# Start-up of the edge-sorting pipeline: record clearing and source-block preparation split so that chunk 0 can be scattered earlier

A Trainium2 kernel in raw Bass, reviewed for correctness before it was run.

## The reference

~~~python
import numpy as np
import jax
import jax.numpy as jnp
def _softmax(x, axis=-1):
    return jax.nn.softmax(x, axis=axis)
def _gelu(x):
    return jax.nn.gelu(x, approximate=True)
def _silu(x):
    return jax.nn.silu(x)
def _sigmoid(x):
    return jax.nn.sigmoid(x)
def _layernorm(x, axis=-1, eps=1e-05):
    m = jnp.mean(x, axis=axis, keepdims=True)
    v = jnp.var(x, axis=axis, keepdims=True)
    return (x - m) / jnp.sqrt(v + eps)
def _scatter_add(tgt, idx, src, axis=0):
    return tgt.at[idx].add(src)
def _segment_sum(src, seg, n):
    return jax.ops.segment_sum(src, seg, n)
kernel_name = 'mk_gnn_resnorm_d1_gnn_r32_bc97b8'
def setup_inputs(seed: int=0):
    np.random.seed(seed)
    _w = jnp.asarray
    def _rec_inputs():
        import jax
        import jax.numpy as jnp
        _gk = jax.random.key(seed)
        x = -0.000202 + 1 * jax.random.normal(jax.random.fold_in(_gk, 1), (3125, 128), jnp.float32)
        _s = jax.random.randint(jax.random.fold_in(_gk, 2), (50000,), 0, 3125, jnp.int32)
        _d = jax.random.randint(jax.random.fold_in(_gk, 3), (50000,), 0, 3125, jnp.int32)
        _loop = jnp.arange(3125, dtype=jnp.int32)
        src = jnp.concatenate([_s, _d, _loop])
        dst = jnp.concatenate([_d, _s, _loop])
        _o = jnp.argsort(dst, stable=True)
        src = src[_o]
        dst = dst[_o]
        edge_attr_16 = -1.40915e-05 + 1.00011 * jax.random.normal(jax.random.fold_in(_gk, 12), (103125, 16), jnp.float32)
        return (x, src, dst, edge_attr_16)
    x, src, dst, edge_attr_16 = _rec_inputs()
    def _L0_gnn_setup():
        import jax, jax.numpy as jnp
        import numpy as np
        N_NODES = 50000
        N_EDGES = 20000
        HIDDEN = 128
        EDGE_FEATS = 16
        NUM_LAYERS = 4
        NUM_GRAPHS = 64
        LN_EPS = 1e-05
        key = jax.random.key(seed)
        ks = jax.random.split(key, 12)
        s = 1.0 / np.sqrt(HIDDEN)
        se = 1.0 / np.sqrt(EDGE_FEATS)
        return {'x': jax.random.normal(ks[0], (N_NODES, HIDDEN), jnp.float32), 'batch_index': jnp.sort(jax.random.randint(ks[1], (N_NODES,), 0, NUM_GRAPHS)), 'edge_index': jax.random.randint(ks[2], (2, N_EDGES), 0, N_NODES), 'edge_attr': jax.random.normal(ks[3], (N_EDGES, EDGE_FEATS), jnp.float32), 'We': jax.random.uniform(ks[4], (EDGE_FEATS, HIDDEN), jnp.float32, -se, se), 'be': jax.random.uniform(ks[5], (HIDDEN,), jnp.float32, -se, se), 'W1': jax.random.uniform(ks[6], (NUM_LAYERS, HIDDEN, HIDDEN), jnp.float32, -s, s), 'b1': jax.random.uniform(ks[7], (NUM_LAYERS, HIDDEN), jnp.float32, -s, s), 'W2': jax.random.uniform(ks[8], (NUM_LAYERS, HIDDEN, HIDDEN), jnp.float32, -s, s), 'b2': jax.random.uniform(ks[9], (NUM_LAYERS, HIDDEN), jnp.float32, -s, s), 'ln_g': jnp.ones((NUM_LAYERS, HIDDEN), jnp.float32), 'ln_b': jnp.zeros((NUM_LAYERS, HIDDEN), jnp.float32)}
    _L0_gnn_all = _L0_gnn_setup()
    _L0_gnn_in = {k: v for k, v in _L0_gnn_all.items() if k in ('We', 'be', 'W1', 'b1', 'W2', 'b2', 'ln_g', 'ln_b')}
    del _L0_gnn_all
    return {'x': x, 'src': src, 'dst': dst, 'edge_attr_16': edge_attr_16, 'L0_gnn_We': _L0_gnn_in['We'], 'L0_gnn_be': _L0_gnn_in['be'], 'L0_gnn_W1': _L0_gnn_in['W1'], 'L0_gnn_b1': _L0_gnn_in['b1'], 'L0_gnn_W2': _L0_gnn_in['W2'], 'L0_gnn_b2': _L0_gnn_in['b2'], 'L0_gnn_ln_g': _L0_gnn_in['ln_g'], 'L0_gnn_ln_b': _L0_gnn_in['ln_b']}
def reference(x, src, dst, edge_attr_16, L0_gnn_We, L0_gnn_be, L0_gnn_W1, L0_gnn_b1, L0_gnn_W2, L0_gnn_b2, L0_gnn_ln_g, L0_gnn_ln_b):
    import jax
    import jax.numpy as jnp
    def _L0_gnn_ref(x, batch_index, edge_index, edge_attr, We, be, W1, b1, W2, b2, ln_g, ln_b):
        import jax, jax.numpy as jnp
        import numpy as np
        N_NODES = 50000
        N_EDGES = 20000
        HIDDEN = 128
        EDGE_FEATS = 16
        NUM_LAYERS = 4
        NUM_GRAPHS = 64
        LN_EPS = 1e-05
        n = x.shape[0]
        src, dst = (edge_index[0], edge_index[1])
        ea = edge_attr @ We + be
        h = x
        for l in range(W1.shape[0]):
            m = jax.nn.relu(h[src] + ea)
            agg = jax.ops.segment_sum(m, dst, num_segments=n)
            z = h + agg
            z = jax.nn.relu(z @ W1[l] + b1[l]) @ W2[l] + b2[l]
            mu = jnp.mean(z, axis=-1, keepdims=True)
            var = jnp.var(z, axis=-1, keepdims=True)
            z = (z - mu) / jnp.sqrt(var + LN_EPS) * ln_g[l] + ln_b[l]
            h = jax.nn.relu(z) + h
        return h
    edge_index = jnp.stack([src, dst])
    batch0 = jnp.zeros((3125,), jnp.int32)
    x = _layernorm(x + _L0_gnn_ref(x, batch0, edge_index, edge_attr_16, L0_gnn_We, L0_gnn_be, L0_gnn_W1, L0_gnn_b1, L0_gnn_W2, L0_gnn_b2, L0_gnn_ln_g, L0_gnn_ln_b), axis=-1)
    return x
_drawn_inputs = setup_inputs
def setup_inputs(seed=0):
    import zlib
    import numpy as np
    out = dict(_drawn_inputs(seed))
    spreads = {'L0_gnn_ln_g': (1.0, 0.2), 'L0_gnn_ln_b': (0.0, 0.1)}
    factors = {'L0_gnn_b1': 8.0, 'L0_gnn_b2': 8.0}
    for name, (base, spread) in spreads.items():
        noise = np.random.default_rng([zlib.crc32(name.encode()), seed]).standard_normal(out[name].shape)
        drawn = base * np.exp(spread * noise) if base else spread * noise
        out[name] = jnp.asarray(drawn.astype(out[name].dtype))
    for name, factor in factors.items():
        out[name] = (out[name] * factor).astype(out[name].dtype)
    return out
~~~

## The kernel before

This version passed the check below.

Parts that the change does not touch are left out, as marked.

~~~python
import concourse.bass as bass
from concourse import mybir
from contextlib import ExitStack
F32 = mybir.dt.float32
BF16 = mybir.dt.bfloat16
FP8 = mybir.dt.float8e4
U8 = mybir.dt.uint8
I32 = mybir.dt.int32
ALU = mybir.AluOpType
ACT = mybir.ActivationFunctionType
AX = mybir.AxisListType
NODES, HID = 3125, 128
EDGES, FEATS = 103125, 16
LAYERS = 4
EPS = 1e-5
P = 128
NB = 125
BLOCKS = NODES // NB
BPG = 5
GROUPS = BLOCKS // BPG
GN = NB * BPG
GF = BPG * HID
GA, GB = 3 * NB, 2 * NB
EPP = 29
CE = P * EPP
CHUNKS = -(-EDGES // CE)
TAIL0 = EDGES - CE
OVERLAP = (CHUNKS - 1) * CE - TAIL0
DIRECT = 6
SORTED = EPP - DIRECT
SPARE = 1
FILLED = BLOCKS + SPARE
FETCHED = SPARE + DIRECT
TILES = FILLED + DIRECT
SLOTS = P * TILES
SORT_SLOTS = P * FILLED
ROWS = SORT_SLOTS + P * SORTED
REC = 20
TB = 4
BATCHES = -(-TILES // TB)
ACT_BATCHES = BLOCKS // TB
RING = 4
FIRST_PART = 17
AHEAD = 2
WIN = 128
ZW = NODES + WIN
WINDOWS = -(-NODES // WIN)
PAIRS = CHUNKS // 2
STACK = 6 * FEATS
NO_BLOCK, NOWHERE = 31.0, -1.0e6
# ... lines 51 to 61 left out
def gnn_kernel(nc, x, src, dst, attr, we, be, w1, b1, w2, b2, ln_g, ln_b, out):
    ctx = ExitStack()
    with ctx:
        def sb(name, shape, dt=F32):
            return ctx.enter_context(nc.sbuf_tensor(name, shape, dt))
        def sem(name):
            return ctx.enter_context(nc.semaphore(name))
        table = nc.dram_tensor("table", (NODES, HID), F32, kind="Internal").ap()
        records = nc.dram_tensor("records", (CHUNKS * ROWS, REC), F32, kind="Internal").ap()
        stacks = nc.dram_tensor("stacks", (CHUNKS, STACK, SLOTS), BF16, kind="Internal").ap()
        picks = nc.dram_tensor("picks", (CHUNKS, NB, BLOCKS * P), U8, kind="Internal").ap()
# ... lines 73 to 104 left out
        EC = CHUNKS * EPP
# ... lines 106 to 154 left out
        z_cols = sb("z_cols", [P, ZW])
        after_ranks = meta[:, :, :].rearrange("p e w -> p (e w)")
        rest = [after_ranks[0:NB, n * GF:(n + 1) * GF] for n in range(2)]
        hid = after_ranks[:, 2 * GF:2 * GF + GN]
        zn = [tmp_a[0:NB, 0:GF], tmp_b[0:NB, 0:GF]]
        stats = sb("stats", [NB, BPG, 6])
        mv = [sb(f"mv{n}", [NB, BPG, 2]) for n in range(2)]
        std = [sb(f"std{n}", [NB, BPG]) for n in range(2)]
        rstd = [sb(f"rstd{n}", [NB, BPG]) for n in range(2)]
        shift = [sb(f"shift{n}", [NB, BPG]) for n in range(2)]
        g_attr = rec[0][:, :, :].rearrange("p t w -> p (t w)")[:, 0:EPP * FEATS]
        g_src = sb("g_src", [P, 1], I32)
        g_dst = sb("g_dst", [P, 1])
        g_feat = sb("g_feat", [P, FEATS])
        g_cols = sb("g_cols", [FEATS, P])
        g_rows = gath[0][:, 0:HID]
        g_msg = msg[0][:, 0:HID]
        g_hot = hot[0][:, 0, :]
        psum = ctx.enter_context(nc.psum_tensor("psum", [P, 8 * 512], F32))
        bank = lambda n, m=1: psum[:, n * 512:(n + m) * 512]
        p_hid, p_z2, p_tr = bank(0, 2), [bank(2, 2), bank(4, 2)], bank(6, 2)
        p_win = [bank(4), bank(5)]
        p_before = [bank(6), bank(7)]
        s_const = sem("consts_made")
        s_zero = sem("zeros_made")
        s_ends = sem("ends_loaded")
        s_x = sem("x_loaded")
        s_we = sem("we_loaded")
        s_par = sem("params_loaded")
        s_cleared = sem("records_cleared")
        s_prep = sem("prep_steps")
        s_prep_pe = sem("prep_products")
        s_masked = sem("overlap_masked")
        s_attr = [sem(f"attr_loaded{n}") for n in range(2)]
        s_rank = sem("rank_steps")
        s_tot = sem("totals_ready")
        s_pre = sem("totals_before")
        s_row = sem("rows_ready")
        s_scat = [sem(f"records_scattered{n}") for n in range(2)]
        s_slot = sem("slots_loaded")
        s_slotfree = sem("slots_used")
        s_unp = sem("unpack_steps")
        s_stackrows = sem("stack_rows_ready")
        s_local = sem("locals_ready")
        s_bc = sem("locals_spread")
# ... lines 200 to 252 left out
        table_view = table.rearrange("(c b p) f -> c p b f", p=NB, b=BPG)
        rec_view = records.rearrange("(k r) w -> k r w", r=ROWS)
        def blocks(ap):
            return ap.rearrange("p (b f) -> p b f", b=BPG)
        def apart(eng):
            eng.sem_inc(s_apart, 1)
        def flat_free(a):
            return a[:, :, :].rearrange("p b t -> p (b t)")
        def flat(a):
            return a.rearrange("(o n) -> o n", o=1)
        def attr_of(k):
            if isinstance(k, int) and k == CHUNKS - 1:
                a = attr[TAIL0:EDGES, :]
            else:
                a = attr[bass.ds(k * CE, CE), :]
            return a.rearrange("(p t) f -> p t f", t=EPP)
        blk = ctx.enter_context(nc.Block())
        @blk.sync
        def _(sp):
            for rows, e in ((dst_i, dst), (src_i, src)):
                last = (CHUNKS - 1) * EPP
                sp.dma_start(rows[:, 0:last].rearrange("p (k t) -> p k t", t=EPP),
                             e[0:(CHUNKS - 1) * CE].rearrange("(k p t) -> p k t", p=P, t=EPP)).then_inc(s_ends, 16)
                sp.dma_start(rows[:, last:EC], e[TAIL0:EDGES].rearrange("(p t) -> p t", t=EPP)).then_inc(s_ends, 16)
            for n in range(2):
                sp.dma_start(rec[n][:, :, 0:FEATS], attr_of(n)).then_inc(s_attr[n], 16)
            for c in range(GROUPS):
                sp.dma_start(blocks(x_rows[:, c, :]), x_view[c]).then_inc(s_x, 16)
            sp.dma_start(be_all[:, :], flat(be).to_broadcast((NB, HID))).then_inc(s_x, 16)
            sp.dma_start(we_f[:, :], we).then_inc(s_we, 16)
            for n in range(STACK // FEATS):
                sp.dma_start(we_rows[n * FEATS:(n + 1) * FEATS, 0, :], we).then_inc(s_we, 16)
            sp.wait_ge(s_zero, 1)
            sp.dma_start(rec_view[:, 0:SORT_SLOTS, :].rearrange("k (p j) w -> p k (j w)", p=P),
                         zeros[:, :].unsqueeze(1).to_broadcast((P, CHUNKS, FILLED * REC))).then_inc(s_cleared, 16)
            sp.dma_start(w12[:, :].rearrange("p (l n) -> p l n", l=LAYERS)[:, :, 0:HID], w1.rearrange("l k n -> k l n")).then_inc(s_par, 16)
            sp.dma_start(w12[:, :].rearrange("p (l n) -> p l n", l=LAYERS)[:, :, HID:2 * HID], w2.rearrange("l k n -> k l n")).then_inc(s_par, 16)
            with nc.allow_non_contiguous_dma(reason="512 biases, once"):
                sp.dma_start(b1_cols[:, :], b1.rearrange("l n -> n l")).then_inc(s_par, 16)
            sp.dma_start(b2_rows[:, :], b2.rearrange("(o l) n -> o (l n)", o=1).to_broadcast((3, LAYERS * HID))).then_inc(s_par, 16)
            for rows, par in ((g_all, ln_g), (b_all, ln_b)):
                sp.dma_start(rows[:, :], par.rearrange("(o l) n -> o (l n)", o=1).to_broadcast((NB, LAYERS * HID))).then_inc(s_par, 16)
            def store_table(first):
                for c in range(GROUPS):
                    sp.wait_ge(s_tab, first + c + 1)
                    sp.dma_start(table_view[c], blocks(tab_rows[:, c, :])).then_inc(s_table, 16)
            store_table(0)
            def read_slots(k, s, use):
                sp.wait_ge(s_slotfree, k + 1)
                sp.wait_ge(s_attr[s], use * 16)
                sp.wait_ge(s_row, k + 1)
                sp.dma_start(slots[:, FILLED:TILES, :], rec[s][:, SORTED:EPP, :]).then_inc(s_slot, 16)
                sp.wait_ge(s_scat[s], use * (16 * SORTED))
                sp.dma_start(slots[:, 0:FILLED, :].rearrange("p j w -> p (j w)"),
                             rec_view[bass.ds(k, 1), 0:SORT_SLOTS, :].rearrange("o (p j) w -> p (o j w)", p=P)).then_inc(s_slot, 16)
            with sp.Fori(0, PAIRS - 2) as i:
                for s in range(2):
# ... lines 310 to 346 left out
        def _(pool):
            G = nc.gpsimd
            G.memset(zeros[:, :], 0.0).then_inc(s_zero, 1)
            G.iota(iota_i[:, :], pattern=[[1, P]], base=0, channel_multiplier=0)
            G.iota(part_i[:, :], pattern=[[0, 1]], base=0, channel_multiplier=1)
            G.iota(base_i, pattern=[[ROWS, CHUNKS], [0, EPP]], base=0, channel_multiplier=0)
            G.iota(lost_i[:, :], pattern=[[P, SORTED]], base=0, channel_multiplier=1)
            G.memset(ident[:, :], 0.0)
            G.memset(ones[:, :], 1.0).then_inc(s_const, 1)
            pool.wait_ge(s_const, 1)
            G.affine_select(out=ident[:, :], in_=ident[:, :], compare_op=ALU.not_equal, fill=1.0,
                            base=0, pattern=[[-1, P]], channel_multiplier=1)
            G.affine_select(out=before_f[:, :], in_=ones[:, :], compare_op=ALU.is_gt, fill=0.0,
                            base=0, pattern=[[1, P]], channel_multiplier=-1).then_inc(s_const, 1)
            last = slice((CHUNKS - 1) * EPP, EC)
            def mask(ap, fill):
                return G.affine_select(out=ap, in_=ap, compare_op=ALU.is_ge, fill=fill,
                                       base=-OVERLAP, pattern=[[1, EPP]], channel_multiplier=EPP)
            pool.wait_ge(s_masked, 1)
            mask(meta[:, last, 1], 0.0)
            mask(dst_f[:, last], NOWHERE).then_inc(s_masked, 1)
            pool.wait_ge(s_masked, 3)
            mask(block_f[:, last], NO_BLOCK).then_inc(s_masked, 1)
            pool.wait_ge(s_cleared, 16)
            def scatter_records(s, tiles):
                for t in tiles:
                    G.indirect_dma_start(out=records, out_offset=bass.IndirectOffsetOnAxis(ap=row_i[s][:, t:t + 1], axis=0),
                                         in_=rec[s][:, t, :], in_offset=None).then_inc(s_scat[s], 16)
            def records_there(k, s, use):
                pool.wait_ge(s_attr[s], use * 16)
                pool.wait_ge(s_row, k + 1)
                apart(pool)
            def scatter_and_gather(k, s, use, use_before):
                records_there(k, s, use)
                scatter_records(s, range(0, FIRST_PART))
                pool.wait_ge(s_table, 16 * GROUPS)
                gather_spare(1 - s, use_before)
                scatter_records(s, range(FIRST_PART, SORTED))
            def gather_spare(s, use):
                pool.wait_ge(s_staged[s], use)
                apart(pool)
                for t in range(FETCHED):
                    G.indirect_dma_start(out=gath[s][:, t * HID:(t + 1) * HID], out_offset=None, in_=table,
                                         in_offset=bass.IndirectOffsetOnAxis(ap=spare_now[s][:, t:t + 1], axis=0),
                                         ).then_inc(s_gath[s], 16)
            records_there(0, 0, 1)
            scatter_records(0, range(SORTED))
            with pool.Fori(0, PAIRS - 1) as i:
                scatter_and_gather(i * 2 + 1, 1, i + 1, i + 1)
                scatter_and_gather(i * 2 + 2, 0, i + 2, i + 1)
            scatter_and_gather(CHUNKS - 1, 1, PAIRS, PAIRS)
            gather_spare(1, PAIRS)
            pool.wait_ge(s_flag, 1)
            flag = pool.value_load(flag_i[0:1, 0:1])
            with pool.Fori(0, LAYERS) as l:
                with pool.If(0 < flag):
                    with pool.Fori(0, EC) as n:
                        pool.wait_ge(s_gtile, l * EC + n + 1)
                        apart(pool)
                        G.indirect_dma_start(out=g_rows, out_offset=None, in_=table,
                                             in_offset=bass.IndirectOffsetOnAxis(ap=g_src[:, 0:1], axis=0)).then_inc(s_ggath, 16)
                n = (l + 1) * GROUPS
                for c in range(GROUPS + 2):
                    if c < GROUPS:
                        pool.wait_ge(s_h, n + c - GROUPS + 1)
                        G.tensor_tensor(out=tab_rows[:, c, :], in0=h_rows[:, c, :], in1=be_wide[:, :], op=ALU.add).then_inc(s_tab, 1)
                    if 1 <= c <= GROUPS:
                        cols = slice((c - 1) * GF, c * GF)
                        pool.wait_ge(s_parts, n + max(c - 2, 0))
                        pool.wait_ge(s_part1, n - GROUPS + c)
                        G.tensor_tensor(out=rest[c % 2][:, :], in0=tab_rows[:, c - 1, :], in1=parts[:, 0, cols], op=ALU.subtract).then_inc(s_rest, 1)
                    if c >= 2:
                        cols = slice((c - 2) * GF, (c - 1) * GF)
                        pool.wait_ge(s_part2, n - GROUPS + c - 1)
                        G.tensor_tensor(out=parts[:, 2, cols], in0=rest[(c - 1) % 2][:, :], in1=parts[:, 1, cols], op=ALU.subtract).then_inc(s_parts, 1)
                with pool.If(l < LAYERS - 1):
                    pool.wait_ge(s_table, (l + 2) * (16 * GROUPS))
                    apart(pool)
                    with pool.Fori(0, PAIRS) as i:
                        for s in range(2):
                            gather_spare(s, (l + 1) * PAIRS + i + 1)
# ... lines 428 to 432 left out
        def _(act):
            S = nc.scalar
# ... lines 435 to 443 left out
            def save_chunk(k, s):
                for b in range(4):
                    act.wait_ge(s_strp, k * 4 + b + 1)
                    lo, hi = b * 8, min(b * 8 + 8, TILES)
                    S.copy(stack_now[s][:, lo * P:hi * P], bank(2 + b % 2).bitcast(BF16)[0:STACK, 0:(hi - lo) * P]).then_inc(s_stc, 1)
                act.wait_ge(s_stc, (k + 1) * 4)
                act.dma_start(stacks[bass.ds(k, 1)].rearrange("o a b -> (o a) b"), stack_now[s][:, :]).then_inc(s_saved, 16)
# ... lines 451 to 466 left out
            def normalize(c, count, z, to):
                act.wait_ge(s_scale, count)
                for b in range(BPG):
                    row = slice(b * HID, (b + 1) * HID)
                    last = S.activation(to[:, row], z[:, row], ACT.Identity, bias=shift[c % 2][:, b:b + 1], scale=rstd[c % 2][:, b:b + 1])
                last.then_inc(s_norm, 1)
            stage(0, 0)
            with act.Fori(0, LAYERS) as l:
# ... lines 475 to 518 left out
        def _(dve):
            V = nc.vector
            TT = V.tensor_tensor
# ... lines 522 to 526 left out
            V.memset(most[:, :], 0.0)
            V.memset(block_all[:, EC:], NO_BLOCK)
            dve.sem_inc(s_slotfree, 1)
            dve.sem_inc(s_savefree, 2)
            dve.sem_inc(s_left, 1)
            dve.sem_inc(s_added, 2)
            dve.sem_inc(s_gfree, 1)
            dve.sem_inc(s_gz, 1)
            dve.wait_ge(s_const, 2)
            V.tensor_copy(iota_f[:, :], iota_i[:, :])
            V.tensor_copy(part_f[:, :], part_i[:, :])
            V.tensor_copy(base_f[:, :], tmp_i[:, :])
            V.tensor_copy(ident_b[:, :], ident[:, :])
            V.tensor_copy(lost_f[:, :], lost_i[:, :])
            prep(V.tensor_copy(before[:, :], before_f[:, :]))
            dve.wait_ge(s_ends, 64)
            prep(V.tensor_copy(dst_f[:, :], dst_i[:, :]))
            by_chunk = lambda a: a.rearrange("p (k t) -> p k t", t=EPP)
            V.tensor_reduce(ends[:, 0, :], by_chunk(dst_f[:, :]), axis=AX.X, op=ALU.min)
            prep(V.tensor_reduce(ends[:, 1, :], by_chunk(dst_f[:, :]), axis=AX.X, op=ALU.max))
            dve.wait_ge(s_prep_pe, 1)
            V.tensor_reduce(span[:, 0:1], bank(0)[0:CHUNKS, 0:P], axis=AX.X, op=ALU.min)
            prep(V.tensor_reduce(span[:, 1:2], bank(0)[0:CHUNKS, P:2 * P], axis=AX.X, op=ALU.max))
            prep(TT(out=span[:, 2:3], in0=span[:, 1:2], in1=span[:, 0:1], op=ALU.subtract))
            dve.wait_ge(s_prep_pe, 2)
            V.tensor_copy(first_i[:, :], bank(1)[0:1, 0:CHUNKS])
            prep(V.tensor_copy(first_row[:, :], bank(1)[0:1, 0:2 * CHUNKS]))
            dve.wait_ge(s_prep_pe, 3)
            prep(V.tensor_copy(first_all[:, :], bank(0)[:, 0:CHUNKS]))
            V.memset(meta[:, :, 3], 0.0)
            prep(V.scalar_tensor_tensor(out=meta[:, :, 1].rearrange("p (k t) -> p k t", t=EPP), in0=by_chunk(dst_f[:, :]), scalar=1.0,
                                        in1=first_all[:, :].unsqueeze(2).to_broadcast((P, CHUNKS, EPP)), op0=ALU.add, op1=ALU.subtract))
            dve.sem_inc(s_masked, 1)
            prep(V.tensor_copy(tmp_a[:, :], src_i[:, :]))
            prep(V.tensor_scalar(tmp_i[:, :], tmp_a[:, :], 1.0 / NB, 0.5 / NB - 0.5, ALU.mult, ALU.add))
            prep(V.tensor_copy(block_f[:, :], tmp_i[:, :]))
            prep(V.scalar_tensor_tensor(out=tmp_a[:, :], in0=block_f[:, :], scalar=-float(NB), in1=tmp_a[:, :], op0=ALU.mult, op1=ALU.add))
            prep(V.tensor_scalar(tmp_b[:, :], tmp_a[:, :], 0.0, None, ALU.is_lt))
            prep(V.scalar_tensor_tensor(out=tmp_b[:, :], in0=tmp_a[:, :], scalar=float(NB), in1=tmp_b[:, :], op0=ALU.is_ge, op1=ALU.subtract))
            TT(out=block_f[:, :], in0=block_f[:, :], in1=tmp_b[:, :], op=ALU.add)
            prep(V.scalar_tensor_tensor(out=tmp_a[:, :], in0=tmp_b[:, :], scalar=-float(NB), in1=tmp_a[:, :], op0=ALU.mult, op1=ALU.add))
            dve.wait_ge(s_masked, 2)
            V.tensor_copy(meta[:, :, 2].bitcast(I32), src_i[:, :])
            V.tensor_scalar(meta[:, :, 0], tmp_a[:, :], 1.0, None, ALU.add).then_inc(s_masked, 1)
            dve.wait_ge(s_masked, 4)
            OWN_STEPS, RANK_STEPS = 2, 15
            rank = Chain(dve, s_rank)
            def rank_own(k):
                rank.at(k * RANK_STEPS)
                rank(TT(out=own[:, :, :], in0=block_all[:, bass.ds(k * EPP, SORTED)].unsqueeze(1).to_broadcast((P, BLOCKS, SORTED)),
                        in1=iota_f[:, 0:BLOCKS].unsqueeze(2).to_broadcast((P, BLOCKS, SORTED)), op=ALU.is_equal))
                rank(V.tensor_tensor_scan(flat_free(run), flat_free(goes_on), flat_free(own), 0.0, ALU.mult, ALU.add))
                dve.sem_inc(s_tot, 1)
            def rank_blocks(k):
                rank.at(k * RANK_STEPS + OWN_STEPS)
                dve.wait_ge(s_pre, 2 * k + 1)
                rank(TT(out=rank_w[:, :, :], in0=run[:, :, :], in1=p_before[0][:, 0:BLOCKS].unsqueeze(2).to_broadcast((P, BLOCKS, SORTED)), op=ALU.add))
                rank(TT(out=rank_w[:, :, :], in0=rank_w[:, :, :], in1=own[:, :, :], op=ALU.mult))
            def rank_over(k):
                rank(V.tensor_reduce(rank1[:, :], rank_w[:, :, :].rearrange("p b t -> p t b"), axis=AX.X, op=ALU.add))
                rank(V.tensor_scalar(over[:, :], rank1[:, :], float(P + 1), None, ALU.is_ge))
                rank(V.tensor_tensor_scan(over_run[:, :], ones[:, 0:SORTED], over[:, :], 0.0, ALU.mult, ALU.add))
                dve.sem_inc(s_tot, 1)
            def rank_rows(k, s):
                edges = bass.ds(k * EPP, SORTED)
                dve.wait_ge(s_pre, 2 * k + 2)
                V.tensor_scalar(tile_f[:, :], block_f[:, edges], -1.0, float(BLOCKS), ALU.mult, ALU.add)
                rank(V.scalar_tensor_tensor(out=rr[:, :], in0=over_run[:, :], scalar=p_before[1][:, 0:1], in1=rank1[:, :], op0=ALU.add, op1=ALU.subtract))
                TT(out=tile_f[:, :], in0=tile_f[:, :], in1=over[:, :], op=ALU.mult)
                rank(TT(out=rr[:, :], in0=rr[:, :], in1=over[:, :], op=ALU.mult))
                TT(out=tile_f[:, :], in0=tile_f[:, :], in1=block_f[:, edges], op=ALU.add)
                rank(TT(out=rr[:, :], in0=rr[:, :], in1=rank1[:, :], op=ALU.add))
                TT(out=most[:, :], in0=most[:, :], in1=rr[:, :], op=ALU.max)
                V.tensor_scalar(bad_f[:, :], rr[:, :], float(P + 1), None, ALU.is_ge)
                rank(V.scalar_tensor_tensor(out=row_f[:, :], in0=rr[:, :], scalar=float(FILLED), in1=tile_f[:, :], op0=ALU.mult, op1=ALU.add))
                V.scalar_tensor_tensor(out=bad_f[:, :], in0=rank1[:, :], scalar=1.0, in1=bad_f[:, :], op0=ALU.is_lt, op1=ALU.add)
                rank(V.tensor_scalar(up[:, :], row_f[:, :], -1.0, float(SORT_SLOTS + FILLED), ALU.mult, ALU.add))
                V.tensor_scalar(row_f[:, :], row_f[:, :], -float(FILLED), None, ALU.add)
                rank(TT(out=up[:, :], in0=up[:, :], in1=lost_f[:, :], op=ALU.add))
# ... lines 606 to 610 left out
            UNPACK_STEPS = 4
            unp = Chain(dve, s_unp)
            def unpack_chunk(k, s):
# ... lines 614 to 619 left out
                V.tensor_copy(local_b[:, :], slots[:, 0:BLOCKS, FEATS]).then_inc(s_local, 1)
                V.tensor_copy(spare_now[s][:, :], slots[:, BLOCKS:TILES, FEATS + 2].bitcast(I32)).then_inc(s_staged[s], 1)
                unp(V.tensor_copy(stack(0), feat))
                unp(TT(out=a_left[:, :, :], in0=feat, in1=stack(0), op=ALU.subtract))
                V.tensor_copy(stack(1), stack(0))
                V.tensor_copy(stack(2), stack(0))
                unp(V.tensor_copy(stack(3), a_left[:, :, :]))
                V.tensor_copy(stack(4), stack(3))
                unp(TT(out=stack(5), in0=a_left[:, :, :], in1=stack(3), op=ALU.subtract))
                dve.sem_inc(s_stackrows, 1)
                V.tensor_copy(targets[:, bass.ds(k * TILES, TILES)], slots[:, :, FEATS + 1])
                V.tensor_copy(spare_src[:, bass.ds(k * FETCHED, FETCHED)], slots[:, BLOCKS:TILES, FEATS + 2].bitcast(I32)).then_inc(s_slotfree, 1)
                for b in range(7):
                    lo, hi = b * 4 * P, min(b * 4 + 4, BLOCKS) * P
                    dve.wait_ge(s_bc, k * 7 + b + 1)
                    apart(dve)
                    V.tensor_scalar(pick_now[s][:, lo:hi], bank(4 + b % 2)[0:NB, 0:hi - lo], part1[0:NB, 0:1], None, ALU.is_equal,
                                    saturate=False).then_inc(s_pick, 1)
                assert unp.n == UNPACK_STEPS
            V.tensor_scalar(iota1[:, :], iota_f[:, :], 1.0, None, ALU.add)
            prep(V.tensor_scalar(part1[:, :], part_f[:, :], 1.0, None, ALU.add))
            for k in range(2):
                rank_own(k)
                rank_blocks(k)
                rank_over(k)
                rank_rows(k, k)
            dve.wait_ge(s_we, 16 * (1 + STACK // FEATS))
            wr = we_rows
            prep(V.tensor_copy(we_stack[:, :], wr[:, 0, :]))
            prep(V.tensor_copy(wr[:, 1, :], we_stack[:, :]))
            prep(TT(out=wr[:, 3, :], in0=wr[:, 0, :], in1=wr[:, 1, :], op=ALU.subtract))
            prep(V.tensor_copy(we_stack[:, :], wr[:, 3, :]))
            prep(V.tensor_copy(wr[:, 2, :], we_stack[:, :]))
            prep(TT(out=wr[:, 3, :], in0=wr[:, 3, :], in1=wr[:, 2, :], op=ALU.subtract))
            for part in range(3):
                V.memset(part_sel[:, part:part + 1], 0.0)
            prep(V.tensor_scalar(part_sel[:, 3:4], part_f[0:STACK, :], 0.0, None, ALU.mult))
            for part, rows in enumerate(((0, 3, 5), (1, 4), (2,))):
                for r in rows:
                    prep(V.tensor_scalar(part_sel[:, 3:4], part_f[0:STACK, :], float(r * FEATS), None, ALU.is_ge))
                    prep(V.scalar_tensor_tensor(out=part_sel[:, 3:4], in0=part_f[0:STACK, :], scalar=float((r + 1) * FEATS),
                                                in1=part_sel[:, 3:4], op0=ALU.is_lt, op1=ALU.mult))
                    prep(TT(out=part_sel[:, part:part + 1], in0=part_sel[:, part:part + 1], in1=part_sel[:, 3:4], op=ALU.add))
            prep(V.tensor_scalar(wr[:, 0, :], wr[:, 1, :], part_sel[:, 0:1], None, ALU.mult))
            prep(V.scalar_tensor_tensor(out=wr[:, 0, :], in0=wr[:, 2, :], scalar=part_sel[:, 1:2], in1=wr[:, 0, :], op0=ALU.mult, op1=ALU.add))
            prep(V.scalar_tensor_tensor(out=we_stack[:, :], in0=wr[:, 3, :], scalar=part_sel[:, 2:3], in1=wr[:, 0, :], op0=ALU.mult, op1=ALU.add))
            dve.wait_ge(s_x, 16 * (GROUPS + 1))
            prep(V.tensor_copy(be_wide[:, :].rearrange("p (b f) -> p b f", b=BPG), be_all[:, :].unsqueeze(1).to_broadcast((NB, BPG, HID))))
            for c in range(GROUPS):
                cols = slice(c * GF, (c + 1) * GF)
                V.tensor_copy(h_rows[:, c, :], x_rows[:, c, :])
                TT(out=tab_rows[:, c, :], in0=x_rows[:, c, :], in1=be_wide[:, :], op=ALU.add).then_inc(s_tab, 1)
                dve.wait_ge(s_tab, c + 1)
                prep(V.tensor_copy(parts[:, 0, cols], tab_rows[:, c, :]))
                prep(TT(out=zn[1], in0=tab_rows[:, c, :], in1=parts[:, 0, cols], op=ALU.subtract))
                prep(V.tensor_copy(parts[:, 1, cols], zn[1]))
                TT(out=parts[:, 2, cols], in0=zn[1], in1=parts[:, 1, cols], op=ALU.subtract).then_inc(s_parts, 1)
                dve.wait_ge(s_parts, c + 1)
            def one_hot(k, c, b):
# ... lines 679 to 704 left out
            def edge_chunk(k, s, c, use):
# ... lines 706 to 712 left out
                add_window(s, c, node)
            left, high = tmp_a[0:3, 0:LAYERS * HID], tmp_b[0:3, 0:LAYERS * HID]
            V.memset(ones_b[:, :], 1.0)
            for n in range(3):
                V.tensor_scalar(part_is[:, n:n + 1], part_f[0:3, :], float(n), None, ALU.is_equal)
            dve.wait_ge(s_par, 16 * 6)
            prep(V.tensor_copy(b2_parts[:, :], b2_rows[:, :]))
            prep(V.tensor_copy(high, b2_parts[:, :]))
            prep(TT(out=left, in0=b2_rows[:, :], in1=high, op=ALU.subtract))
            V.tensor_scalar(b2_rows[:, :], high, part_is[:, 0:1], None, ALU.mult)
            prep(V.tensor_copy(b2_parts[:, :], left))
            prep(V.tensor_copy(high, b2_parts[:, :]))
            prep(TT(out=left, in0=left, in1=high, op=ALU.subtract))
            prep(V.scalar_tensor_tensor(out=b2_rows[:, :], in0=high, scalar=part_is[:, 1:2], in1=b2_rows[:, :], op0=ALU.mult, op1=ALU.add))
            prep(V.scalar_tensor_tensor(out=b2_parts[:, :], in0=left, scalar=part_is[:, 2:3], in1=b2_rows[:, :], op0=ALU.mult, op1=ALU.add))
            dve.wait_ge(s_zc, GROUPS)
            rank_own(2)
            with dve.Fori(0, PAIRS - 1) as i:
                for s in range(2):
                    k = i * 2 + s
                    unpack_chunk(k, s)
                    one_hot(k, k, 0)
                    rank_blocks(k + 2)
                    rank_over(k + 2)
                    one_hot(k, k, 1)
                    rank_rows(k + 2, s)
                    for b in range(2, BATCHES):
                        if b == 4:
                            node = first_node(k)
                        if b == 5:
                            rank_own(k + 3)
                        one_hot(k, k, b)
# ... lines 745 to 772 left out
            UPD_STEPS = 4
            def by_layer(ap, l):
                return ap[:, bass.ds(l * HID, HID)].unsqueeze(1).to_broadcast((NB, BPG, HID))
            def statistics(z, c):
# ... lines 777 to 780 left out
                for b in range(BPG):
                    last = V.bn_aggr(mv[c % 2][:, b, :], stats[:, b, :])
                last.then_inc(s_var, 1)
            def scale(c, count):
                dve.wait_ge(s_std, count)
                upd(V.reciprocal(rstd[c % 2][:, :], std[c % 2][:, :]))
                V.scalar_tensor_tensor(out=shift[c % 2][:, :], in0=mv[c % 2][:, :, 0], scalar=-1.0, in1=rstd[c % 2][:, :],
                                       op0=ALU.mult, op1=ALU.mult).then_inc(s_scale, 1)
            with dve.Fori(0, LAYERS) as l:
                with dve.If(0 < flag):
# ... lines 791 to 795 left out
                    with dve.Fori(0, CHUNKS) as k:
                        dve.wait_ge(s_gattr, (l * CHUNKS + k + 1) * 16)
                        apart(dve)
                        with dve.Fori(0, EPP) as t:
# ... lines 800 to 803 left out
                            V.tensor_copy(g_dst[:, :], dst_f[:, bass.ds(at, 1)])
                            V.tensor_copy(g_src[:, :], src_i[:, bass.ds(at, 1)]).then_inc(s_gtile, 1)
                            dve.wait_ge(s_gtr, n + 1)
                            V.tensor_copy(g_cols[:, :], bank(0)[0:FEATS, 0:P]).then_inc(s_gcols, 1)
# ... lines 808 to 854 left out
        def _(pe):
            T = nc.tensor
            def transpose_h(rows):
                for b in range(BPG):
                    last = T.transpose(p_tr[:, b * HID:b * HID + NB], rows[:, b * HID:(b + 1) * HID], ident[0:NB, 0:NB])
                last.then_inc(s_htr, 1)
            pe.wait_ge(s_const, 2)
            pe.wait_ge(s_prep, 3)
# ... lines 863 to 881 left out
            def unpack_products(k):
                pe.wait_ge(s_local, k + 1)
                for b in range(7):
                    if b >= 2:
                        pe.wait_ge(s_pick, k * 7 + b - 1)
                    for j in range(b * 4, min(b * 4 + 4, BLOCKS)):
                        last = T.matmul(bank(4 + b % 2)[:, (j % 4) * P:(j % 4 + 1) * P], local_b[:, j:j + 1].to_broadcast((P, P)),
                                        ident_b[:, :], start=True, stop=True)
                    last.then_inc(s_bc, 1)
                pe.wait_ge(s_stackrows, k + 1)
                for b in range(4):
                    if b >= 2:
                        pe.wait_ge(s_stc, k * 4 + b - 1)
                    for j in range(b * 8, min(b * 8 + 8, TILES)):
                        last = T.transpose(bank(2 + b % 2).bitcast(BF16)[0:STACK, (j % 8) * P:(j % 8 + 1) * P],
                                           stack_rows[:, j, :], ident_b[:, :])
                    last.then_inc(s_strp, 1)
            pe.sem_inc(s_sc, RING)
            def sums(b, s, parts_base):
# ... lines 901 to 903 left out
                for j in range(b * TB, min((b + 1) * TB, TILES)):
# ... lines 905 to 909 left out
                    last = T.matmul(to, stack_now[s][:, j * P:(j + 1) * P], we_stack[:, :], start=(j >= BLOCKS), stop=True)
                last.then_inc(s_sum, 1)
            def scatter(b, s, c):
                pe.wait_ge(s_hot, c * BATCHES + b + 1)
# ... lines 914 to 917 left out
                for j in range(b * TB, min((b + 1) * TB, TILES)):
                    m = j - b * TB
                    last = T.matmul(p_win[s][:, 0:WIN], msg[b % RING][:, m * HID:(m + 1) * HID], hot[b % RING][:, m, :],
                                    start=(j == 0), stop=(j == TILES - 1))
                last.then_inc(s_sc, 1)
            def edge_chunk(s, c, parts_base=None, next_loaded=None):
                for b in range(BATCHES):
# ... lines 925 to 960 left out
            with pe.Fori(0, LAYERS) as l:
                with pe.If(0 < flag):
                    for c in range(GROUPS):
                        pe.wait_ge(s_gz, l * GROUPS + c + 1)
                        for b in range(BPG):
                            last = T.transpose(p_tr[:, b * HID:b * HID + NB], h_rows[:, c, b * HID:(b + 1) * HID], ident[0:NB, 0:NB])
                        last.then_inc(s_gtrh, 1)
                    with pe.Fori(0, EC) as t:
                        n = l * EC + t
# ... lines 970 to 975 left out
                        with pe.Fori(0, WINDOWS) as w:
                            pe.wait_ge(s_ghot, n * WINDOWS + w + 1)
                            T.matmul(p_win[0][:, 0:WIN], g_msg, g_hot, start=True, stop=True).then_inc(s_gwin, 1)
                    pe.wait_ge(s_gadd, (l + 1) * (EC * WINDOWS))
                    apart(pe)
                def hidden(c):
# ... lines 982 to 992 left out
                for c in range(GROUPS):
# ... lines 994 to 998 left out
                    for b in range(BPG):
                        T.matmul(z[:, b * HID:(b + 1) * HID], ones_b[:, :], b2_parts[:, bass.ds(l * HID, HID)], start=True, stop=False)
                        last = T.matmul(z[:, b * HID:(b + 1) * HID], hid[:, b * NB:(b + 1) * NB], w_now[:, HID:2 * HID],
                                        start=False, stop=True)
                    last.then_inc(s_z2p, 1)
                    if c + 1 < GROUPS:
                        hidden(c + 1)
# ... lines 1006 to 1022 left out
_INS = ["x", "src", "dst", "edge_attr_16", "L0_gnn_We", "L0_gnn_be", "L0_gnn_W1", "L0_gnn_b1", "L0_gnn_W2", "L0_gnn_b2",
        "L0_gnn_ln_g", "L0_gnn_ln_b"]
def kernel(**inputs):
# ... lines 1026 to 1031 left out
    for name in _INS:
        a = _np.ascontiguousarray(inputs[name])
        arrays[f"in_{name}"] = a
        args.append(nc.dram_tensor(f"in_{name}", a.shape, _mybir.dt.from_np(a.dtype), kind="ExternalInput").ap())
    args.append(nc.dram_tensor("out", (NODES, HID), F32, kind="ExternalOutput").ap())
# ... lines 1037 to 1040 left out
~~~

## The change

The change shortens the path to the first record scatter. Clearing of the DRAM record slots is split into chunks 0–1 and the rest, each with its own semaphore. The source-block and local-index computation becomes a helper, `sources`, run first on the two chunks the prologue ranks and on the remaining chunks afterwards. GpSimd scatters chunk 0 before it masks the overlap of the last chunk in `block_f`, and VectorE waits for that mask only before it ranks chunk 2.

~~~diff
--- before.py
+++ after.py
@@ -180,9 +180,9 @@
         s_ends = sem("ends_loaded")
         s_x = sem("x_loaded")
         s_we = sem("we_loaded")
         s_par = sem("params_loaded")
-        s_cleared = sem("records_cleared")
+        s_cleared = [sem(f"records_cleared{n}") for n in range(2)]
         s_prep = sem("prep_steps")
         s_prep_pe = sem("prep_products")
         s_masked = sem("overlap_masked")
         s_attr = [sem(f"attr_loaded{n}") for n in range(2)]
@@ -282,10 +282,11 @@
             sp.dma_start(we_f[:, :], we).then_inc(s_we, 16)
             for n in range(STACK // FEATS):
                 sp.dma_start(we_rows[n * FEATS:(n + 1) * FEATS, 0, :], we).then_inc(s_we, 16)
             sp.wait_ge(s_zero, 1)
-            sp.dma_start(rec_view[:, 0:SORT_SLOTS, :].rearrange("k (p j) w -> p k (j w)", p=P),
-                         zeros[:, :].unsqueeze(1).to_broadcast((P, CHUNKS, FILLED * REC))).then_inc(s_cleared, 16)
+            for n, (lo, hi) in enumerate(((0, 2), (2, CHUNKS))):
+                sp.dma_start(rec_view[lo:hi, 0:SORT_SLOTS, :].rearrange("k (p j) w -> p k (j w)", p=P),
+                             zeros[:, :].unsqueeze(1).to_broadcast((P, hi - lo, FILLED * REC))).then_inc(s_cleared[n], 16)
             sp.dma_start(w12[:, :].rearrange("p (l n) -> p l n", l=LAYERS)[:, :, 0:HID], w1.rearrange("l k n -> k l n")).then_inc(s_par, 16)
             sp.dma_start(w12[:, :].rearrange("p (l n) -> p l n", l=LAYERS)[:, :, HID:2 * HID], w2.rearrange("l k n -> k l n")).then_inc(s_par, 16)
             with nc.allow_non_contiguous_dma(reason="512 biases, once"):
                 sp.dma_start(b1_cols[:, :], b1.rearrange("l n -> n l")).then_inc(s_par, 16)
@@ -364,11 +365,9 @@
                                        base=-OVERLAP, pattern=[[1, EPP]], channel_multiplier=EPP)
             pool.wait_ge(s_masked, 1)
             mask(meta[:, last, 1], 0.0)
             mask(dst_f[:, last], NOWHERE).then_inc(s_masked, 1)
-            pool.wait_ge(s_masked, 3)
-            mask(block_f[:, last], NO_BLOCK).then_inc(s_masked, 1)
-            pool.wait_ge(s_cleared, 16)
+            pool.wait_ge(s_cleared[0], 16)
             def scatter_records(s, tiles):
                 for t in tiles:
                     G.indirect_dma_start(out=records, out_offset=bass.IndirectOffsetOnAxis(ap=row_i[s][:, t:t + 1], axis=0),
                                          in_=rec[s][:, t, :], in_offset=None).then_inc(s_scat[s], 16)
@@ -390,8 +389,11 @@
                                          in_offset=bass.IndirectOffsetOnAxis(ap=spare_now[s][:, t:t + 1], axis=0),
                                          ).then_inc(s_gath[s], 16)
             records_there(0, 0, 1)
             scatter_records(0, range(SORTED))
+            pool.wait_ge(s_masked, 3)
+            mask(block_f[:, last], NO_BLOCK).then_inc(s_masked, 1)
+            pool.wait_ge(s_cleared[1], 16)
             with pool.Fori(0, PAIRS - 1) as i:
                 scatter_and_gather(i * 2 + 1, 1, i + 1, i + 1)
                 scatter_and_gather(i * 2 + 2, 0, i + 2, i + 1)
             scatter_and_gather(CHUNKS - 1, 1, PAIRS, PAIRS)
@@ -538,8 +540,9 @@
             V.tensor_copy(base_f[:, :], tmp_i[:, :])
             V.tensor_copy(ident_b[:, :], ident[:, :])
             V.tensor_copy(lost_f[:, :], lost_i[:, :])
             prep(V.tensor_copy(before[:, :], before_f[:, :]))
+            V.memset(meta[:, :, 3], 0.0)
             dve.wait_ge(s_ends, 64)
             prep(V.tensor_copy(dst_f[:, :], dst_i[:, :]))
             by_chunk = lambda a: a.rearrange("p (k t) -> p k t", t=EPP)
             V.tensor_reduce(ends[:, 0, :], by_chunk(dst_f[:, :]), axis=AX.X, op=ALU.min)
@@ -552,24 +555,24 @@
             V.tensor_copy(first_i[:, :], bank(1)[0:1, 0:CHUNKS])
             prep(V.tensor_copy(first_row[:, :], bank(1)[0:1, 0:2 * CHUNKS]))
             dve.wait_ge(s_prep_pe, 3)
             prep(V.tensor_copy(first_all[:, :], bank(0)[:, 0:CHUNKS]))
-            V.memset(meta[:, :, 3], 0.0)
             prep(V.scalar_tensor_tensor(out=meta[:, :, 1].rearrange("p (k t) -> p k t", t=EPP), in0=by_chunk(dst_f[:, :]), scalar=1.0,
                                         in1=first_all[:, :].unsqueeze(2).to_broadcast((P, CHUNKS, EPP)), op0=ALU.add, op1=ALU.subtract))
             dve.sem_inc(s_masked, 1)
-            prep(V.tensor_copy(tmp_a[:, :], src_i[:, :]))
-            prep(V.tensor_scalar(tmp_i[:, :], tmp_a[:, :], 1.0 / NB, 0.5 / NB - 0.5, ALU.mult, ALU.add))
-            prep(V.tensor_copy(block_f[:, :], tmp_i[:, :]))
-            prep(V.scalar_tensor_tensor(out=tmp_a[:, :], in0=block_f[:, :], scalar=-float(NB), in1=tmp_a[:, :], op0=ALU.mult, op1=ALU.add))
-            prep(V.tensor_scalar(tmp_b[:, :], tmp_a[:, :], 0.0, None, ALU.is_lt))
-            prep(V.scalar_tensor_tensor(out=tmp_b[:, :], in0=tmp_a[:, :], scalar=float(NB), in1=tmp_b[:, :], op0=ALU.is_ge, op1=ALU.subtract))
-            TT(out=block_f[:, :], in0=block_f[:, :], in1=tmp_b[:, :], op=ALU.add)
-            prep(V.scalar_tensor_tensor(out=tmp_a[:, :], in0=tmp_b[:, :], scalar=-float(NB), in1=tmp_a[:, :], op0=ALU.mult, op1=ALU.add))
-            dve.wait_ge(s_masked, 2)
-            V.tensor_copy(meta[:, :, 2].bitcast(I32), src_i[:, :])
-            V.tensor_scalar(meta[:, :, 0], tmp_a[:, :], 1.0, None, ALU.add).then_inc(s_masked, 1)
-            dve.wait_ge(s_masked, 4)
+            def sources(e):
+                a, b, block = tmp_a[:, e], tmp_b[:, e], block_f[:, e]
+                V.tensor_copy(meta[:, e, 2].bitcast(I32), src_i[:, e])
+                prep(V.tensor_copy(a, src_i[:, e]))
+                prep(V.tensor_scalar(tmp_i[:, e], a, 1.0 / NB, 0.5 / NB - 0.5, ALU.mult, ALU.add))
+                prep(V.tensor_copy(block, tmp_i[:, e]))
+                prep(V.scalar_tensor_tensor(out=a, in0=block, scalar=-float(NB), in1=a, op0=ALU.mult, op1=ALU.add))
+                prep(V.tensor_scalar(b, a, 0.0, None, ALU.is_lt))
+                prep(V.scalar_tensor_tensor(out=b, in0=a, scalar=float(NB), in1=b, op0=ALU.is_ge, op1=ALU.subtract))
+                prep(TT(out=block, in0=block, in1=b, op=ALU.add))
+                prep(V.scalar_tensor_tensor(out=a, in0=b, scalar=-float(NB), in1=a, op0=ALU.mult, op1=ALU.add))
+                prep(V.tensor_scalar(meta[:, e, 0], a, 1.0, None, ALU.add))
+            sources(slice(0, 2 * EPP))
             OWN_STEPS, RANK_STEPS = 2, 15
             rank = Chain(dve, s_rank)
             def rank_own(k):
                 rank.at(k * RANK_STEPS)
@@ -642,8 +645,10 @@
                 rank_own(k)
                 rank_blocks(k)
                 rank_over(k)
                 rank_rows(k, k)
+            sources(slice(2 * EPP, EC))
+            dve.sem_inc(s_masked, 1)
             dve.wait_ge(s_we, 16 * (1 + STACK // FEATS))
             wr = we_rows
             prep(V.tensor_copy(we_stack[:, :], wr[:, 0, :]))
             prep(V.tensor_copy(wr[:, 1, :], we_stack[:, :]))
@@ -725,8 +730,9 @@
             prep(TT(out=left, in0=left, in1=high, op=ALU.subtract))
             prep(V.scalar_tensor_tensor(out=b2_rows[:, :], in0=high, scalar=part_is[:, 1:2], in1=b2_rows[:, :], op0=ALU.mult, op1=ALU.add))
             prep(V.scalar_tensor_tensor(out=b2_parts[:, :], in0=left, scalar=part_is[:, 2:3], in1=b2_rows[:, :], op0=ALU.mult, op1=ALU.add))
             dve.wait_ge(s_zc, GROUPS)
+            dve.wait_ge(s_masked, 4)
             rank_own(2)
             with dve.Fori(0, PAIRS - 1) as i:
                 for s in range(2):
                     k = i * 2 + s
~~~

## The check

The check is the build for the chip, then a run in the instruction-level simulator with its race detector on. The run must end, and the outputs must be finite and agree with the reference within bounds. The ways it can end:

A. it passes
B. a data race: two accesses to the same memory (SBUF, PSUM or DRAM) that nothing orders, a PSUM bank conflict among them
C. a semaphore race: a wait that different increments can meet, or an increment or clear that is not ordered with a wait and can change what the wait sees
D. deadlock or hang: instructions wait on each other for ever, whether the build finds the cycle, the simulator stops, or the run times out
E. NaN or inf turns up in an output or on the way
F. wrong values: finite, but they differ from the reference by more than the check allows
G. a read of memory that was never written or still holds another tile's data, or an access out of bounds
H. the build refuses the kernel: no space, an operand or instruction that the hardware rules do not allow, or a check of the builder such as low-precision accumulation
I. the chip stops the program with an error

## The review, before the run

Sizes: EPP = 29, CE = 3712, CHUNKS = 28, EC = 812, PAIRS = 14, ROWS = 6272. `last` covers columns 783–811; the first `sources` slice covers 0–57.

**`s_masked` counts.** There are four increments.
- D1: the first VectorE `sem_inc`.
- P1: GpSimd's `mask(dst_f…)`.
- D2: VectorE's `sem_inc` after the second `sources`.
- P2: `mask(block_f…)`.

`dve.wait_ge(s_masked, 2)` is gone, so P1 and D2 are no longer ordered with each other.
- Wait 1 needs D1, since D2 follows D1 on the same engine and P1 follows the wait.
- Wait 3 needs D1, P1 and D2, because P2 comes after that wait.
- Wait 4 needs all four, and no wait for 2 remains.

Each wait therefore has only one set of increments that can meet it. A detector demanding totally ordered increments would object. However, unordered increments met by a wait on the total already exist (`s_we`, `s_scat`).

**`meta`.** GpSimd rewrites `meta[:, last, 1]` while VectorE may be writing columns 0 and 2 of the same records in `sources(slice(2 * EPP, EC))`. The bytes are disjoint but interleaved. The two `w12` loads, `[:, :, 0:HID]` and `[:, :, HID:2*HID]`, are also unordered and interleaved, and the earlier version passed with them. Column 1 is finished by `prep` before D1. The first `sources` and the copies for chunks 0–1 stay below column 58.

**`block_f`.** Ranks 0 and 1 read columns 0–22 and 29–51, all written by the first slice. P2's mask follows D2, which follows a completed `prep`. `rank_own(2)` follows `wait_ge(s_masked, 4)`, so chunk 27 is seen masked.

**`dst_f`.** VectorE's prologue reads end before D1. The later fallback read (`g_dst`) comes after wait 4.

**`records` in DRAM.** The first clear covers chunks 0–1 and the second covers 2–27. Chunk 0's scatter addresses rows 0–6271, while the second clear starts at row 12544. Whole-tensor treatment of scatters would already have flagged chunk 1's scatter beside the `read_slots(0)` load. Chunk 1 onward follows `wait_ge(s_cleared[1], 16)`. Separate semaphores matter, because the Trainium skill's "DMA: Bandwidth & Descriptors" warns that a shared count can be filled by the other transfer. `read_slots` inherits the order through `s_scat`. The broadcast shapes agree: (128, 2, 520) and (128, 26, 520).

**Deadlock.** GpSimd's `records_there(0, 0, 1)` needs `s_attr[0]` and `s_row` = 1. VectorE reaches rank 0 without waiting for GpSimd's masks or scatters. D2 needs only the prologue ranks and the PE totals. P2 then releases VectorE. The second clear waits only for `s_zero`. No cycle appears.

**Same-engine hazards.** The skill's "VectorE: DVE Perf Modes" says the drain does not protect a read-after-write. Every dependent step in `sources` is wrapped in `prep`, now including the block add and column 0. The unwrapped copy to column 2 and the moved `memset` each precede a later waited step.

**`s_prep` numbering.** The helper adds 9 steps per call, 18 in place of 7. Everything up to `meta[:, :, 1]` still makes 8 steps, so PE's visible wait for 3 and the waits for the span and first-row products keep their meaning. A hidden wait on a later absolute count would be met early. Later PE work can be ordered by `s_local`, `s_stackrows` and similar, so this is a small risk.

**Aliases.** `base_i` is copied out of `tmp_i` before `sources` writes it. `zn`, `left` and `high` reuse `tmp_a` and `tmp_b` only after the second call. The earlier `memset` of `meta[:, :, 3]` is safe unless `dst_i` shares `meta`, and nothing shown suggests it.

**Numerics and shapes.** The arithmetic is unchanged and applied to slices. Bitcasts of strided slices occur elsewhere (`slots[…].bitcast(I32)`).

Least trust: the dropped wait for 2, with P1 and D2 unordered and `meta` columns written concurrently.

A 79%, B 8%, C 6%, D 3%, E 0.5%, F 1.5%, G 1%, H 0.5%, I 0.5%

Forecast: A

## The result

The version passed the check.

## An earlier try

An earlier version of this change failed with a semaphore race:

~~~text
SemaphoreRace: Pool (I-349) waits for semaphore $106 records_cleared >= 16, which can be met by SP (I-72) (incremented it to 16) and also by SP (I-73) (incremented it to 32): on hardware the wait may pass after either.
~~~

From that version to this one:

~~~diff
--- before.py
+++ after.py
@@ -175,19 +175,19 @@
         p_hid, p_z2, p_tr = bank(0, 2), [bank(2, 2), bank(4, 2)], bank(6, 2)
         p_win = [bank(4), bank(5)]
         p_before = [bank(6), bank(7)]
         s_const = sem("consts_made")
         s_zero = sem("zeros_made")
         s_ends = sem("ends_loaded")
         s_x = sem("x_loaded")
         s_we = sem("we_loaded")
         s_par = sem("params_loaded")
-        s_cleared = sem("records_cleared")
+        s_cleared = [sem(f"records_cleared{n}") for n in range(2)]
         s_prep = sem("prep_steps")
         s_prep_pe = sem("prep_products")
         s_masked = sem("overlap_masked")
         s_attr = [sem(f"attr_loaded{n}") for n in range(2)]
         s_rank = sem("rank_steps")
         s_tot = sem("totals_ready")
         s_pre = sem("totals_before")
         s_row = sem("rows_ready")
         s_scat = [sem(f"records_scattered{n}") for n in range(2)]
@@ -277,21 +277,21 @@
             for n in range(2):
                 sp.dma_start(rec[n][:, :, 0:FEATS], attr_of(n)).then_inc(s_attr[n], 16)
             for c in range(GROUPS):
                 sp.dma_start(blocks(x_rows[:, c, :]), x_view[c]).then_inc(s_x, 16)
             sp.dma_start(be_all[:, :], flat(be).to_broadcast((NB, HID))).then_inc(s_x, 16)
             sp.dma_start(we_f[:, :], we).then_inc(s_we, 16)
             for n in range(STACK // FEATS):
                 sp.dma_start(we_rows[n * FEATS:(n + 1) * FEATS, 0, :], we).then_inc(s_we, 16)
             sp.wait_ge(s_zero, 1)
-            for lo, hi in ((0, 2), (2, CHUNKS)):
+            for n, (lo, hi) in enumerate(((0, 2), (2, CHUNKS))):
                 sp.dma_start(rec_view[lo:hi, 0:SORT_SLOTS, :].rearrange("k (p j) w -> p k (j w)", p=P),
-                             zeros[:, :].unsqueeze(1).to_broadcast((P, hi - lo, FILLED * REC))).then_inc(s_cleared, 16)
+                             zeros[:, :].unsqueeze(1).to_broadcast((P, hi - lo, FILLED * REC))).then_inc(s_cleared[n], 16)
             sp.dma_start(w12[:, :].rearrange("p (l n) -> p l n", l=LAYERS)[:, :, 0:HID], w1.rearrange("l k n -> k l n")).then_inc(s_par, 16)
             sp.dma_start(w12[:, :].rearrange("p (l n) -> p l n", l=LAYERS)[:, :, HID:2 * HID], w2.rearrange("l k n -> k l n")).then_inc(s_par, 16)
             with nc.allow_non_contiguous_dma(reason="512 biases, once"):
                 sp.dma_start(b1_cols[:, :], b1.rearrange("l n -> n l")).then_inc(s_par, 16)
             sp.dma_start(b2_rows[:, :], b2.rearrange("(o l) n -> o (l n)", o=1).to_broadcast((3, LAYERS * HID))).then_inc(s_par, 16)
             for rows, par in ((g_all, ln_g), (b_all, ln_b)):
                 sp.dma_start(rows[:, :], par.rearrange("(o l) n -> o (l n)", o=1).to_broadcast((NB, LAYERS * HID))).then_inc(s_par, 16)
             def store_table(first):
                 for c in range(GROUPS):
@@ -360,21 +360,19 @@
             G.affine_select(out=before_f[:, :], in_=ones[:, :], compare_op=ALU.is_gt, fill=0.0,
                             base=0, pattern=[[1, P]], channel_multiplier=-1).then_inc(s_const, 1)
             last = slice((CHUNKS - 1) * EPP, EC)
             def mask(ap, fill):
                 return G.affine_select(out=ap, in_=ap, compare_op=ALU.is_ge, fill=fill,
                                        base=-OVERLAP, pattern=[[1, EPP]], channel_multiplier=EPP)
             pool.wait_ge(s_masked, 1)
             mask(meta[:, last, 1], 0.0)
             mask(dst_f[:, last], NOWHERE).then_inc(s_masked, 1)
-            pool.wait_ge(s_masked, 3)
-            mask(block_f[:, last], NO_BLOCK).then_inc(s_masked, 1)
-            pool.wait_ge(s_cleared, 16)
+            pool.wait_ge(s_cleared[0], 16)
             def scatter_records(s, tiles):
                 for t in tiles:
                     G.indirect_dma_start(out=records, out_offset=bass.IndirectOffsetOnAxis(ap=row_i[s][:, t:t + 1], axis=0),
                                          in_=rec[s][:, t, :], in_offset=None).then_inc(s_scat[s], 16)
             def records_there(k, s, use):
                 pool.wait_ge(s_attr[s], use * 16)
                 pool.wait_ge(s_row, k + 1)
                 apart(pool)
             def scatter_and_gather(k, s, use, use_before):
@@ -386,19 +384,21 @@
             def gather_spare(s, use):
                 pool.wait_ge(s_staged[s], use)
                 apart(pool)
                 for t in range(FETCHED):
                     G.indirect_dma_start(out=gath[s][:, t * HID:(t + 1) * HID], out_offset=None, in_=table,
                                          in_offset=bass.IndirectOffsetOnAxis(ap=spare_now[s][:, t:t + 1], axis=0),
                                          ).then_inc(s_gath[s], 16)
             records_there(0, 0, 1)
             scatter_records(0, range(SORTED))
-            pool.wait_ge(s_cleared, 32)
+            pool.wait_ge(s_masked, 3)
+            mask(block_f[:, last], NO_BLOCK).then_inc(s_masked, 1)
+            pool.wait_ge(s_cleared[1], 16)
             with pool.Fori(0, PAIRS - 1) as i:
                 scatter_and_gather(i * 2 + 1, 1, i + 1, i + 1)
                 scatter_and_gather(i * 2 + 2, 0, i + 2, i + 1)
             scatter_and_gather(CHUNKS - 1, 1, PAIRS, PAIRS)
             gather_spare(1, PAIRS)
             pool.wait_ge(s_flag, 1)
             flag = pool.value_load(flag_i[0:1, 0:1])
             with pool.Fori(0, LAYERS) as l:
                 with pool.If(0 < flag):
@@ -642,19 +642,18 @@
             V.tensor_scalar(iota1[:, :], iota_f[:, :], 1.0, None, ALU.add)
             prep(V.tensor_scalar(part1[:, :], part_f[:, :], 1.0, None, ALU.add))
             for k in range(2):
                 rank_own(k)
                 rank_blocks(k)
                 rank_over(k)
                 rank_rows(k, k)
             sources(slice(2 * EPP, EC))
             dve.sem_inc(s_masked, 1)
-            dve.wait_ge(s_masked, 4)
             dve.wait_ge(s_we, 16 * (1 + STACK // FEATS))
             wr = we_rows
             prep(V.tensor_copy(we_stack[:, :], wr[:, 0, :]))
             prep(V.tensor_copy(wr[:, 1, :], we_stack[:, :]))
             prep(TT(out=wr[:, 3, :], in0=wr[:, 0, :], in1=wr[:, 1, :], op=ALU.subtract))
             prep(V.tensor_copy(we_stack[:, :], wr[:, 3, :]))
             prep(V.tensor_copy(wr[:, 2, :], we_stack[:, :]))
             prep(TT(out=wr[:, 3, :], in0=wr[:, 3, :], in1=wr[:, 2, :], op=ALU.subtract))
             for part in range(3):
@@ -726,18 +725,19 @@
             prep(V.tensor_copy(high, b2_parts[:, :]))
             prep(TT(out=left, in0=b2_rows[:, :], in1=high, op=ALU.subtract))
             V.tensor_scalar(b2_rows[:, :], high, part_is[:, 0:1], None, ALU.mult)
             prep(V.tensor_copy(b2_parts[:, :], left))
             prep(V.tensor_copy(high, b2_parts[:, :]))
             prep(TT(out=left, in0=left, in1=high, op=ALU.subtract))
             prep(V.scalar_tensor_tensor(out=b2_rows[:, :], in0=high, scalar=part_is[:, 1:2], in1=b2_rows[:, :], op0=ALU.mult, op1=ALU.add))
             prep(V.scalar_tensor_tensor(out=b2_parts[:, :], in0=left, scalar=part_is[:, 2:3], in1=b2_rows[:, :], op0=ALU.mult, op1=ALU.add))
             dve.wait_ge(s_zc, GROUPS)
+            dve.wait_ge(s_masked, 4)
             rank_own(2)
             with dve.Fori(0, PAIRS - 1) as i:
                 for s in range(2):
                     k = i * 2 + s
                     unpack_chunk(k, s)
                     one_hot(k, k, 0)
                     rank_blocks(k + 2)
                     rank_over(k + 2)
                     one_hot(k, k, 1)
~~~

## Which parts matter

Each of these was run through the same check:

- the change without its part at lines 394 to 394 (from `with pool.Fori(0, PAIRS - 1) as i:`) of the kernel before: deadlocked ("DeadlockException: Deadlock detected! / simulate(): machine quiescent with 10 timeline(s) still parked — deadlock: /   core 0 I-129: parked on SemWait { wait: SyncWait { sync_type: semaphore, id: 120, ant_name: Some("slots_used"), wait_mode: sem_ge_reg, wait_value: None, wait_reg: Some("SP_tmp_118") }, receive_overhead_ns: 0 }")

## Why

**Separate clear semaphores.** The earlier try put both clears on one `s_cleared`. It failed because GpSimd's wait for 16 "can be met by SP (I-72) (incremented it to 16) and also by SP (I-73) (incremented it to 32)". The passing version gives each clear its own: `.then_inc(s_cleared[n], 16)`, `pool.wait_ge(s_cleared[0], 16)` and `pool.wait_ge(s_cleared[1], 16)`. Each wait then has one DMA behind it. This matches the Trainium skill's "DMA: Bandwidth & Descriptors": two transfers in flight on one semaphore can fill the count before the first has landed.

**Chunk 0's scatter beside the second clear.** ROWS is 128·26 + 128·23 = 6272. Chunk 0's rows are 0–6271 if the left-out end of `rank_rows` adds base 0. The second clear starts at chunk 2, row 12544. The two may overlap in time but, on that reading, not in rows. From chunk 1 on, every scatter stands after `pool.wait_ge(s_cleared[1], 16)`. Dropping that wait alone would leave scatters of chunk 2 onward with no wait on the semaphore of the zero fill of their own rows (not run).

**`s_masked`.** Four increments exist:
- VectorE's first, after `meta[:, :, 1]` is written;
- GpSimd's after `mask(dst_f[:, last], NOWHERE)`;
- VectorE's second, after `sources(slice(2 * EPP, EC))`;
- GpSimd's after `mask(block_f[:, last], NO_BLOCK)`.

The fourth follows `pool.wait_ge(s_masked, 3)`, so that wait needs exactly the other three. `dve.wait_ge(s_masked, 4)` needs all four. The middle two are unordered, but no remaining wait for 2 could tell them apart.

**Order of waiters.** In VectorE's code, the second `sources` and its increment come first, then `dve.wait_ge(s_masked, 4)`, then the loop with `unpack_chunk`. In GpSimd's code, chunk 0's scatter comes first, then the `block_f` mask, then its loop.

The run with the GpSimd part before that loop left out removed the mask and its increment, and deadlocked. By count, `s_masked` then stops at 3, and VectorE waits for a fourth that no code makes. SP is downstream: `read_slots` waits on `s_slotfree`, which in the code shown is raised past its first increment only in `unpack_chunk`. The printed parked wait is on `slots_used`, which fits. The other nine timelines are not printed.

A slip close by: leaving the wait for 4 where it stood, before the prologue ranks. VectorE would then wait for GpSimd's mask, while that mask waits for VectorE's later second increment (not run).

**`block_f`.** The prologue ranks read columns 0–22 and 29–51, inside the first slice of 0–57. The masked columns, 783–811, are written by the second `sources` before the mask runs, and `rank_own(2)` stands after the wait for 4. Masking before the second `sources` would let it overwrite the mask, and chunk 27's repeated edges would be ranked as real (not run).

**`meta`.** With the wait for 2 gone, GpSimd's `mask(meta[:, last, 1], 0.0)` may overlap VectorE's writes to columns 0 and 2. The words are disjoint and the race detector accepted it.

**Not settled.** The earlier try also placed the `block_f` mask and the wait for 4 elsewhere. Its run stopped at the semaphore race, so it says nothing about those moves. No run separates the moved `memset`, the extra `prep` steps or the dropped wait for 2. The bodies of `prep` and `Chain` and some of the PE waits are left out.

## On a chip

The pass leaves open whether GpSimd and VectorE, writing neighbouring words of the same `meta` records at once, keep each other's words on the chip; nothing shown measures this. That the full count on each clear's own semaphore means its zeros have landed rests on the DMA page named above; the two clears are not ordered with each other. Whether chunk 0 is scattered sooner on a chip rests on nothing shown.

## The review in hindsight

The forecast of A was right. Two steps decided it. One was the list of the four `s_masked` increments, with each remaining wait tied to a single set. The other was the remark that "Separate semaphores matter", which names exactly the fault that stopped the earlier try. The step "P2 then releases VectorE" in the deadlock trace fits the run without GpSimd's part: with that mask gone, the machine parked.

One argument was weaker than it looked. The review leaned on `s_we` and `s_scat` as precedents for unordered increments, but those are DMA increments, whereas here two compute engines increment one semaphore. What closes the case is the review's own list: the fourth increment sits behind the wait for 3, so nothing else can meet that wait.

The place named as least trusted, the dropped wait for 2 with interleaved `meta` writes, caused no failure. Its words were disjoint, as the review had worked out.

## What to carry to other kernels

When one transfer is split so that an early consumer can start on the first part, give each part its own semaphore: a wait for the first part's count on a shared one can be met by the other part. When a step that increments a semaphore is moved, list every increment and every wait again, and check that the moved increment does not end up behind the wait it must satisfy, nor go missing: the run without the moved GpSimd step deadlocked. Before dropping a middle wait, check that every wait that remains needs one definite set of increments, and check every pair of accesses that the dropped wait had kept in order.
